# Rescheduling of the start-up loads, first-tile routing logits, x1-row reloads and DVE order in the fused macaron kernel

A Trainium2 kernel in raw Bass, reviewed for correctness before it was run.

## The reference

~~~python
import numpy as np
import jax
import jax.numpy as jnp
def _softmax(x, axis=-1):
    return jax.nn.softmax(x, axis=axis)
def _gelu(x):
    return jax.nn.gelu(x, approximate=True)
def _silu(x):
    return jax.nn.silu(x)
def _sigmoid(x):
    return jax.nn.sigmoid(x)
def _layernorm(x, axis=-1, eps=1e-05):
    m = jnp.mean(x, axis=axis, keepdims=True)
    v = jnp.var(x, axis=axis, keepdims=True)
    return (x - m) / jnp.sqrt(v + eps)
def _scatter_add(tgt, idx, src, axis=0):
    return tgt.at[idx].add(src)
def _segment_sum(src, seg, n):
    return jax.ops.segment_sum(src, seg, n)
kernel_name = 'mk_macaron_d1_jaxref_r8_12f43a'
def setup_inputs(seed: int=0):
    np.random.seed(seed)
    _w = jnp.asarray
    def _L0_attn_setup():
        import jax, jax.numpy as jnp
        import numpy as np
        def _rope_cos_sin(m, d, dtype=jnp.float32):
            i = jnp.arange(d // 2, dtype=dtype)
            theta = jnp.power(jnp.asarray(10000.0, dtype), -2.0 * (i - 1.0) / d)
            pos = jnp.arange(m, dtype=dtype)
            ang = pos[:, None] * theta[None, :]
            return (jnp.cos(ang), jnp.sin(ang))
        def _rotate(t, cos, sin):
            te = t[..., 0::2]
            to = t[..., 1::2]
            re = te * cos + to * sin
            ro = -te * sin + to * cos
            return jnp.stack((re, ro), axis=-1).reshape(t.shape)
        key = jax.random.key(seed)
        k1, k2, k3, k4 = jax.random.split(key, 4)
        b, m, d = (4, 256, 128)
        scale = 1.0 / np.sqrt(d)
        return {'x': jax.random.normal(k1, (b, m, d), dtype=jnp.float32), 'w_q': jax.random.normal(k2, (d, d), dtype=jnp.float32) * scale, 'w_k': jax.random.normal(k3, (d, d), dtype=jnp.float32) * scale, 'w_v': jax.random.normal(k4, (d, d), dtype=jnp.float32) * scale}
    _L0_attn_in = _L0_attn_setup()
    def _L0_ffn_setup():
        import jax, jax.numpy as jnp
        import numpy as np
        from jax import lax
        DIM = 128
        INTER = 64
        N_EXPERTS = 16
        TOPK = 4
        ROUTE_SCALE = 2.5
        VOCAB = 4000
        def _silu_and_mul(gu):
            gate, up = jnp.split(gu, 2, axis=-1)
            return jax.nn.silu(gate) * up
        key = jax.random.key(seed)
        ks = jax.random.split(key, 8)
        x = jax.random.normal(ks[0], (2, 64, DIM), dtype=jnp.float32)
        input_ids = jax.random.randint(ks[1], (2, 64), 0, VOCAB)
        s = 0.02
        gate_w = jax.random.normal(ks[2], (N_EXPERTS, DIM), dtype=jnp.float32) * s
        gate_b = jax.random.normal(ks[3], (N_EXPERTS,), dtype=jnp.float32) * s
        w13 = jax.random.normal(ks[4], (N_EXPERTS, 2 * INTER, DIM), dtype=jnp.float32) * s
        w2 = jax.random.normal(ks[5], (N_EXPERTS, DIM, INTER), dtype=jnp.float32) * s
        w13_s = jax.random.normal(ks[6], (2 * INTER, DIM), dtype=jnp.float32) * s
        w2_s = jax.random.normal(ks[7], (DIM, INTER), dtype=jnp.float32) * s
        return {'x': x, 'input_ids': input_ids, 'gate_w': gate_w, 'gate_b': gate_b, 'w13': w13, 'w2': w2, 'w13_s': w13_s, 'w2_s': w2_s}
    _L0_ffn_in = _L0_ffn_setup()
    _d = {'L0_attn_x': _L0_attn_in['x'], 'L0_attn_w_q': _L0_attn_in['w_q'], 'L0_attn_w_k': _L0_attn_in['w_k'], 'L0_attn_w_v': _L0_attn_in['w_v'], 'L0_ffn_input_ids': _L0_ffn_in['input_ids'], 'L0_ffn_gate_w': _L0_ffn_in['gate_w'], 'L0_ffn_gate_b': _L0_ffn_in['gate_b'], 'L0_ffn_w13': _L0_ffn_in['w13'], 'L0_ffn_w2': _L0_ffn_in['w2'], 'L0_ffn_w13_s': _L0_ffn_in['w13_s'], 'L0_ffn_w2_s': _L0_ffn_in['w2_s']}
    _x0 = _d['L0_attn_x']
    _d['L0_attn_x'] = jax.random.normal(jax.random.fold_in(jax.random.key(seed), 1), (8, 1024, 128), dtype=_x0.dtype)
    del _x0
    return _d
def reference(L0_attn_x, L0_attn_w_q, L0_attn_w_k, L0_attn_w_v, L0_ffn_input_ids, L0_ffn_gate_w, L0_ffn_gate_b, L0_ffn_w13, L0_ffn_w2, L0_ffn_w13_s, L0_ffn_w2_s):
    def _L0_attn_ref(x, w_q, w_k, w_v):
        import jax, jax.numpy as jnp
        import numpy as np
        def _rope_cos_sin(m, d, dtype=jnp.float32):
            i = jnp.arange(d // 2, dtype=dtype)
            theta = jnp.power(jnp.asarray(10000.0, dtype), -2.0 * (i - 1.0) / d)
            pos = jnp.arange(m, dtype=dtype)
            ang = pos[:, None] * theta[None, :]
            return (jnp.cos(ang), jnp.sin(ang))
        def _rotate(t, cos, sin):
            te = t[..., 0::2]
            to = t[..., 1::2]
            re = te * cos + to * sin
            ro = -te * sin + to * cos
            return jnp.stack((re, ro), axis=-1).reshape(t.shape)
        b, m, d = x.shape
        q = jnp.einsum('bmd,ed->bme', x, w_q)
        k = jnp.einsum('bmd,ed->bme', x, w_k)
        v = jnp.einsum('bmd,ed->bme', x, w_v)
        cos, sin = _rope_cos_sin(m, d, x.dtype)
        q_rot = _rotate(q, cos, sin)
        k_rot = _rotate(k, cos, sin)
        scores = jnp.einsum('bqd,bkd->bqk', q_rot, k_rot) / jnp.sqrt(jnp.asarray(d, x.dtype))
        causal = jnp.tril(jnp.ones((m, m), dtype=bool))
        scores = jnp.where(causal[None], scores, jnp.asarray(-jnp.inf, scores.dtype))
        attn = jax.nn.softmax(scores, axis=-1)
        return jnp.einsum('bqk,bkd->bqd', attn, v)
    def _L0_ffn_ref(x, input_ids, gate_w, gate_b, w13, w2, w13_s, w2_s):
        import jax, jax.numpy as jnp
        import numpy as np
        from jax import lax
        DIM = 128
        INTER = 64
        N_EXPERTS = 16
        TOPK = 4
        ROUTE_SCALE = 2.5
        VOCAB = 4000
        def _silu_and_mul(gu):
            gate, up = jnp.split(gu, 2, axis=-1)
            return jax.nn.silu(gate) * up
        B, S, D = x.shape
        xt = x.reshape(-1, D)
        T = xt.shape[0]
        scores = jax.nn.sigmoid(xt.astype(jnp.float32) @ gate_w.T)
        biased = scores + gate_b
        _, idx = lax.top_k(biased, TOPK)
        w = jnp.take_along_axis(scores, idx, axis=-1)
        w = w / jnp.sum(w, axis=-1, keepdims=True)
        w = w * ROUTE_SCALE
        comb = jnp.zeros((T, N_EXPERTS), jnp.float32)
        comb = comb.at[jnp.arange(T)[:, None], idx].add(w)
        comb = comb.astype(x.dtype)
        def expert_body(y, args):
            w13_e, w2_e, c_e = args
            h = _silu_and_mul(xt @ w13_e.T)
            return (y + c_e[:, None] * (h @ w2_e.T), None)
        y, _ = lax.scan(expert_body, jnp.zeros_like(xt), (w13, w2, comb.T))
        y = y + _silu_and_mul(xt @ w13_s.T) @ w2_s.T
        return y.astype(x.dtype).reshape(B, S, D)
    x = L0_attn_x
    x = x + 0.5 * _L0_ffn_ref(_layernorm(x, axis=-1), L0_ffn_input_ids, L0_ffn_gate_w, L0_ffn_gate_b, L0_ffn_w13, L0_ffn_w2, L0_ffn_w13_s, L0_ffn_w2_s)
    x = x + _L0_attn_ref(_layernorm(x, axis=-1), L0_attn_w_q, L0_attn_w_k, L0_attn_w_v)
    x = x + 0.5 * _L0_ffn_ref(_layernorm(x, axis=-1), L0_ffn_input_ids, L0_ffn_gate_w, L0_ffn_gate_b, L0_ffn_w13, L0_ffn_w2, L0_ffn_w13_s, L0_ffn_w2_s)
    return x
_drawn_inputs = setup_inputs
def setup_inputs(seed=0):
    import zlib
    import numpy as np
    out = dict(_drawn_inputs(seed))
    spreads = {}
    factors = {'L0_ffn_gate_w': 8.0,
     'L0_ffn_gate_b': 8.0,
     'L0_ffn_w13': 8.0,
     'L0_ffn_w2': 8.0,
     'L0_ffn_w13_s': 8.0,
     'L0_ffn_w2_s': 8.0}
    for name, (base, spread) in spreads.items():
        noise = np.random.default_rng([zlib.crc32(name.encode()), seed]).standard_normal(out[name].shape)
        drawn = base * np.exp(spread * noise) if base else spread * noise
        out[name] = jnp.asarray(drawn.astype(out[name].dtype))
    for name, factor in factors.items():
        out[name] = (out[name] * factor).astype(out[name].dtype)
    return out
~~~

## The kernel before

This version passed the check below.

Parts that the change does not touch are left out, as marked.

~~~python
from contextlib import ExitStack
import numpy as np
import concourse.bass as bass
from concourse import mybir
P = 128
B, M, D = 8, 1024, 128
INTER, NEXP, TOPK = 64, 16, 4
ROUTE_SCALE = 2.5
EPS = 1e-5
TILE = 512
NB = TILE // P
TILES = B * M // TILE
PAIRS = NEXP * INTER // P
UNITS = PAIRS + 1
QB = M // P
SCORE_SCALE = float(1.0 / np.sqrt(np.float32(D)))
MASKED = -3.0e38
SENTINEL, TAKEN = -3.0e38, 3.0e38
TINY = 1.0e-30
ROUTE = 13
PT_CHUNKS = 12
RING = 4
TURNS = TILES // RING
F32 = mybir.dt.float32
F32R = mybir.dt.float32r
ALU = mybir.AluOpType
ACT = mybir.ActivationFunctionType
AX_X = mybir.AxisListType.X
G_BANK, U_BANK, YT_BANK, Y_BANK, T_BANK = (0, 1), (2, 3), 4, (5, 6), 7
PT_BANK, O_BANK, M_BANK = 4, 6, (5, 7)
SPREAD_BANK = 4, 5, 4, 4
START_U_BANK = 2, 3, 6
STEP_ITEMS = [[("xnT", 0), ("xnT", 1)], [("qk", 0), ("qk", 1)], [("v", 0), ("v", 1)], [("qk", 2), ("v", 2)],
              [("qk", 3), ("probT", 4)], [("probT", 5)], [("probT", 6), ("v", 3)], [("probT", 7)]]
SLOTS = [item for step in STEP_ITEMS for item in step]
HI_STEP = {3: 0, 4: 1, 6: 2, 7: 3}
TURNED = 2
XS_BANK = 5, 3
PACK_BANK = 1
LAST_BANK = 5, 7
FIRST_ITEMS = [[("qk", 0), ("xnT", 1)], [], [("qk", 1)], [], [], [("v", 0)], [("qk", 2)], [], []]
FIRST_BANK = {("xnT", 0): 7, ("qk", 0): 4, ("xnT", 1): 7, ("qk", 1): 7, ("v", 0): 7, ("qk", 2): 5, ("v", 1): 7,
              ("qk", 3): 5, ("v", 2): 7, ("v", 3): 3}
FIRST_SIN, FIRST_ADD = {2: 0, 4: 1}, {3: 0, 5: 1}
FIRST_HI = {5: 0, 7: 1}
FIRST_XN = [[], [], [0, 1], [2], [3, 4], [5], [6], [7], []]
XNT_STEP = 6
# ... lines 48 to 53 left out
QK = 4
ROPE_BUFS = 2
LAG = 3
ROPE_TILES = range(4, 10)
COMB_PAIRS = (0, 1), (1, 2), (2, 4), (4, 6), (6, PAIRS)
SPREAD = 4
SWAP_GROUP = 3
EVEN_ROWS = 4,
ON_DVE = 2
AHEAD = 3
WARM = 16, 5
G = P // NB
TURN_DMAS = 16 * NB
ROW_DMAS = 16 * NB
TURN_AHEAD = 4
ROOT_D = float(np.sqrt(np.float32(D)))
MEAN_SCALE, DEV_SCALE = -1.0 / (D * ROOT_D), 1.0 / ROOT_D
def macaron(nc, x, x_t, w13T, w2T, wqkvT, gwT, gate_b, ident_d, mask_d, cos_d, sin_d, comb_d, x1_d, x1_rows,
            x2_d, stat_d, out_t):
    x_v = x.rearrange("b (n p) d -> p (b n) d", p=P)
    with ExitStack() as ctx:
        def sb(name, shape, dt=F32):
            return ctx.enter_context(nc.sbuf_tensor(name, shape, dt))
        def sem(name):
            return ctx.enter_context(nc.semaphore(name))
        bank = ctx.enter_context(nc.psum_tensor("bank", [P, 8, 512], F32))
        X = sb("X", [P, (B + 1) * QB, D])
# ... lines 81 to 213 left out
        xl_done = sem("xl_done")
        logits_ready = sem("logits_ready")
        logitsT_ready = sem("logitsT_ready")
        logitsT_copied = sem("logitsT_copied")
        gsilu_done = sem("gsilu_done")
        route_step = sem("route_step")
# ... lines 220 to 238 left out
        turn_written = sem("turn_written")
        x_done = sem("x_done")
        a_stats_done = sem("a_stats_done")
        a_mv_done = sem("a_mv_done")
# ... lines 243 to 297 left out
        def end_Y(a):
            return bank[:, (Y_BANK[1], T_BANK)[a], end_cols(a)]
        def end_G(a):
            return bank[:, (G_BANK[1], YT_BANK)[a], end_cols(a)]
# ... lines 302 to 318 left out
        def stats_count(T, base):
            return T - (13 if base else -1)
        def means_count(T, base):
            return T - (7 if base else 3)
        block = ctx.enter_context(nc.Block())
        @block.sync
        def _(sp):
            def load(dst, src, s):
                sp.dma_start(dst, src).then_inc(s, 16)
            load(X[:, 0:NB, :], x_v[:, 0:NB, :], x_loaded[0])
            load(ident[:], ident_d, gate_loaded)
            load(gw_f[:], gwT, gate_loaded)
            load(gb[:], gate_b, gate_loaded)
            load(w13_f[:, early[0], :], w13T[:, early[0], :], w13_loaded[0])
            load(X[:, NB:2 * NB, :], x_v[:, NB:2 * NB, :], x_loaded[1])
            load(w13_f[:, early[1], :], w13T[:, early[1], :], w13_loaded[1])
            load(X[:, 2 * NB:3 * NB, :], x_v[:, 2 * NB:3 * NB, :], x_loaded[2])
            load(w13_f[:, early[2], :], w13T[:, early[2], :], w13_loaded[2])
            load(w2_f, w2T, w2_loaded)
            load(X[:, 3 * NB:4 * NB, :], x_v[:, 3 * NB:4 * NB, :], x_loaded[3])
            for r in range(RING):
                load(xT[r], x_t[:, TILE * r:TILE * (r + 1)], xT_moved[r])
            def load_x(T, q):
                sp.dma_start(X[:, tile_blocks(T), :], x_v[:, tile_blocks(T), :]).then_inc(x_next[q], 16)
            load_x(RING, 0)
            load_x(RING + 1, 1)
            load(wqkv_f, wqkvT, attn_loaded)
            def store_x1(T, r):
                sp.wait_ge(xr_done, T + 1)
                sp.dma_start(x1_d[:, bass.ds(TILE * T, TILE)], xT[r]).then_inc(xT_moved[r], 16)
            def load_xT(T, r, turn):
                sp.wait_ge(xT_moved[r], 32 * turn)
                sp.dma_start(xT[r], x_t[:, bass.ds(TILE * T, TILE)]).then_inc(xT_moved[r], 16)
            def comb_rows(T, q, first=0, base=0, ahead=True, swap=None, store_behind=None, x_tile=None):
                sp.wait_ge(combT_done, T + 1)
                sp.dma_start(comb_d[q].rearrange("e (a t) -> a e t", a=NB), combT[q][:]).then_inc(comb_written, 16)
# ... lines 355 to 358 left out
                for g, (j0, j1) in enumerate(COMB_PAIRS):
# ... lines 360 to 363 left out
                    for a in range(2 if j0 >= first else 0):
                        sp.dma_start(comb_b[q][a * INTER:(a + 1) * INTER, j0:j1, :],
                                     src[a:a + 1, j0:j1, :].to_broadcast([INTER, j1 - j0, TILE])
                                     ).then_inc(comb_loaded[q][g], 16)
                if ahead:
                    wait(sp, xs_done, scaled_count(T + 1, base))
                    sp.dma_start(rows[:], comb_d[q, NEXP:NEXP + 2, :].rearrange("(a e) t -> a e t", a=1
# ... lines 371 to 375 left out
            def write_x1_rows(T, src):
                sp.wait_ge(turn_done, T + 1)
                wait(sp, turn_written, turned_count(T))
                sp.dma_start(x1_rows[T], src).then_inc(turn_written, 16)
            def load_x1_rows(T):
                sp.wait_ge(turn_written, turned_count(T + 1))
                wait(sp, x_done, ROW_DMAS * T)
                for a in range(NB):
                    sp.dma_start(X[G * a:G * (a + 1), tile_blocks(T), :],
                                 x1_rows[T, :, P * a:P * (a + 1)].rearrange("(i r) x -> r i x", i=NB)).then_inc(x_done, 16)
            def write_x2(T, src):
                sp.wait_ge(turn_done, T + TILES + 1)
# ... lines 388 to 395 left out
            def ffn_first():
                comb_rows(0, 0, SPREAD)
                comb_rows(1, 1)
                for T in range(2, TILES):
                    comb_rows(T, T % 2, 0, 0, T + 2 < TILES, 0 if T == TILES - 1 else None, store_x1,
                              T + 4 if T + 4 < TILES else None)
                    if T + 2 < TILES:
                        sp.wait_ge(turn_done, T - 1)
                        load_xT(T + 2, (T + 2) % RING, (T + 2) // RING)
                    if T in ROPE_TILES:
                        dst, src = ((mask, mask_d), (cos, cos_d), (sin, sin_d))[(T - ROPE_TILES[0]) // 2]
                        half = (slice(None), T % 2) if dst is not mask else (slice(None), slice((M + P) // 2 * (T % 2), (M + P) // 2 * (T % 2 + 1)))
                        load(dst[half], src[half], rope_loaded)
                    if T == TILES - 1:
                        swap_halves(0, 1)
                    write_x1_rows(T - 2, turned[T % 2])
                    if T >= NB:
                        load_x1_rows(T - NB)
                store_x1(TILES - 2, RING - 2)
                swap_halves(0, 2)
                write_x1_rows(TILES - 2, a_turned[0])
                swap_halves(0, 3)
                store_x1(TILES - 1, RING - 1)
            def ffn_second():
                comb_rows(TILES, 0, 0, TILES)
                sp.wait_ge(scores_ready, B * QB)
                sp.wait_ge(a_xs_done, 2 * (B - TURNED + 1))
                load_x2(2, 2)
                load_x2(3, 3)
                comb_rows(TILES + 1, 1, 0, TILES)
                for T in range(TURN_AHEAD, TILES):
                    write_x2(T, turned[T % 2])
                    comb_rows(TILES + T - 2, T % 2, 0, TILES, True, None, store)
                    sp.wait_ge(xT_moved[T % RING], 16 * (T // RING + 2 * TURNS))
                    load_x2(T, T % RING)
                for T in range(2 * TILES - 2, 2 * TILES):
                    comb_rows(T, T % 2, 0, TILES, False, None, store)
# ... lines 433 to 438 left out
            def swap_halves(b, n):
                s = n % ROPE_BUFS
                sp.wait_ge(qk_copied, QK * b + n + 1)
                for a in range(2):
                    sp.dma_start(qk_x[s][a * INTER:(a + 1) * INTER, :],
                                 qk_f[s][(1 - a) * INTER:(2 - a) * INTER, :]).then_inc(qk_swapped[s], 16)
            def attn_rows(b, n):
                sp.dma_start(a_rows[n], stat_d[2 * n:2 * n + 2, :].rearrange("(a e) t -> a e t", a=1
                                                                             ).to_broadcast([P, 2, TILE])
                             ).then_inc(a_rows_loaded[n], 16)
            def attn_batch(b):
                swap_halves(b + 1, 0)
                swap_halves(b + 1, 1)
                if isinstance(b, int) and b == 0:
                    write_x1_rows(TILES - 1, a_turned[1])
                    load_x1_rows(TILES - 4)
                    load_x1_rows(TILES - 3)
                    for r in range(RING):
                        sp.wait_ge(xT_moved[r], 32 * TURNS)
                else:
                    sp.wait_ge(a_xs_done, 2 * b)
                if isinstance(b, int) and b + TURNED == B:
                    sp.wait_ge(turn_written, turned_count(TILES + 2))
                    sp.dma_start(a_xT, x2_d[:, 0:M]).then_inc(a_xT_loaded, 16)
                else:
                    sp.dma_start(a_xT, x1_d[:, bass.ds(M * (b + TURNED), M)]).then_inc(a_xT_loaded, 16)
                sp.wait_ge(a_packT_done, b + 1)
                sp.dma_start(stat_d.rearrange("e (n t) -> (e n) t", n=NB), packT[:]).then_inc(a_stat_written, 16)
                sp.wait_ge(a_stat_written, 16 * (b + 1))
                attn_rows(b, 0)
                swap_halves(b + 1, 2)
                attn_rows(b, 1)
                swap_halves(b + 1, 3)
                if isinstance(b, int) and b == 0:
                    load_x1_rows(TILES - 2)
                    load_x1_rows(TILES - 1)
                if isinstance(b, int) and b >= B - 3:
                    for a in range(2):
# ... lines 477 to 489 left out
        def _(pool):
# ... lines 491 to 540 left out
            def ffn_tile(base, turn, c, first_batch=None):
                T, q = RING * turn + c, c % 2
                last, t = False, None
                if isinstance(T, int):
                    t = T - base
                    last = t == TILES - 1
                ahead = t is None or t + 2 < TILES
                for j in range(UNITS):
                    g, k = (q + j) % 2, j % 3
# ... lines 550 to 569 left out
                    elif j == 2 and (t is None or t + 3 < TILES):
                        ffn_rows(T + 3, 1 - q, base)
                    if j == 3 and ahead:
                        ffn_center(T + 2, base, turn + (c + 2) // RING, (c + 2) % RING)
            def ffn(base):
# ... lines 575 to 652 left out
            def rope_low(b, p, n):
                pool.wait_ge(qkT_h_done, QK * b + n + 1)
                low_half(qkT_l[p][:, qk_part(n), qk_cols(n)], rot[n % ROPE_BUFS][:], qkT_h[p][:, qk_part(n), qk_cols(n)],
                         qkT_l_done)
            def attn_prep(b, p, center=True, ahead=True):
                rope_sin(b, 0)
                rope_add(b, 0)
# ... lines 660 to 669 left out
                if center:
                    attn_center(b + 1, 1)
                if ahead:
                    attn_pack(b + 2)
                rope_low(b, p, 2)
# ... lines 675 to 692 left out
        def _(act):
# ... lines 694 to 704 left out
            def opening_xh(T, q):
                act.wait_ge(xnT_ready, opening_count(T))
                copy(xh[q][:], bank[:, T_BANK, :]).then_inc(xh_done, 1)
            def ffn_xh(T, q, base):
                act.wait_ge(gate_ready, UNITS * (T - 1))
                act.wait_ge(xs_done, scaled_count(T, base))
                copy(xh[q][:], bank[:, T_BANK, :]).then_inc(xh_done, 1)
            def ffn_means(T, Tx, q, part, base):
                act.wait_ge(mv_done, ln_count(T - 1, base))
                for n in (2 * part, 2 * part + 1):
                    x = row_block(Tx, n) if base else raw_block(Tx, n)
                    ins = nc.scalar.activation(unused[:, n, :, :], x, ACT.Identity, scale=MEAN_SCALE, accum_out=mv[:, NB * q + n, 0:1])
                if part:
                    ins.then_inc(means_done, 1)
            def ffn_vars(T, Tx, q, part, base):
                act.wait_ge(means_done, means_count(T, base))
                for n in (2 * part, 2 * part + 1):
                    x = row_block(Tx, n) if base else raw_block(Tx, n)
                    ins = nc.scalar.activation(unused[:, n, :, :], x, ACT.Square, bias=mv[:, NB * q + n, 0:1], scale=DEV_SCALE,
                                               accum_out=mv[:, NB * q + n, 1:2])
                if part:
                    ins.then_inc(mv_done, 1)
            def ffn_logitsT(T, base):
                act.wait_ge(logitsT_ready, T + 1)
                for n in range(NB):
                    ins = copy(logitsT[2 * NEXP * n:2 * NEXP * (n + 1), :], bank[0:2 * NEXP, T_BANK, n * P:(n + 1) * P])
                ins.then_inc(logitsT_copied, 1)
            def ffn_exp_neg(T):
                act.wait_ge(route_step, ROUTE * T + 1)
                nc.scalar.activation(gsilu, logit0, ACT.Exp, scale=-1.0).then_inc(gsilu_done, 1)
            def ffn_gsilu(T):
                act.wait_ge(route_step, ROUTE * T + 3)
                nc.scalar.activation(gsilu, logit[:], ACT.Silu).then_inc(gsilu_done, 1)
            def ffn_silu(T, q, j):
                g = (q + j) % 2
                act.wait_ge(gate_ready, UNITS * T + j + 1)
                if isinstance(T, int) and T == 0 and j < SPREAD:
                    nc.scalar.activation(silu_s[:, j, :], bank[:, G_BANK[g], :], ACT.Silu).then_inc(silu_done, 1)
                elif j < PAIRS:
                    nc.scalar.activation(bank[:, G_BANK[g], :], bank[:, G_BANK[g], :], ACT.Silu).then_inc(silu_done, 1)
# ... lines 745 to 779 left out
            def ffn_tile(base, turn, c, first_batch=None):
# ... lines 781 to 785 left out
                start = first and base == 0
                ahead = t is None or t + 2 < TILES
                for j in range(UNITS):
                    if first_batch == 1 and j >= 1:
                        for item in FIRST_ITEMS[j - 1]:
                            attn_item(item, 0, 0, True)
                        if j in FIRST_HI:
                            attn_hi(FIRST_HI[j], 0, 0)
# ... lines 794 to 799 left out
                    if j >= NB and j < PAIRS and (t is None or t + TURN_AHEAD < TILES):
                        if j == NB and not base:
                            act.wait_ge(x_next[q], 16 * (2 * turn + c // 2 + 1))
                        (ffn_means if j < NB + 2 else ffn_vars)(T + TURN_AHEAD, T + TURN_AHEAD - base, q, j % 2, base)
                    if j == (PAIRS if start else PAIRS - 1) and ahead:
                        ffn_xh(T + 2, q, base)
                    if j >= (2 if start else 1):
# ... lines 807 to 817 left out
                    if first_batch == 0 and j == XNT_STEP + 1:
                        attn_item(("xnT", 0), 0, 0, True)
                    if first_batch == 1:
                        for n in FIRST_XN[j]:
                            attn_xn(1, n)
            def ffn(base):
# ... lines 824 to 857 left out
                T = base + TILES - 1
# ... lines 859 to 865 left out
                if start:
                    attn_item(("qk", 3), 0, 0, True)
                    nc.scalar.activation(table[:, 0:1], X[:, B * QB, 0:1], ACT.Exp)
                    attn_exp(0, 0, 0)
            def attn_item(item, b, p, prologue=False):
                kind, n = item
                m = m_bank(item, prologue)
# ... lines 873 to 917 left out
            def ffn_prep(i):
                T = TILES
# ... lines 920 to 923 left out
                elif i == 7:
                    attn_xh(B, 1)
                    nc.scalar.activation(table[:, 1:2], X[:, B * QB, 0:1], ACT.Silu)
            def attn_batch(b, p, first=False, last=False, ahead=True):
                for i in range(QB):
                    before, after = ([], []) if last else step_items(i)
# ... lines 930 to 933 left out
                    for item in before:
                        attn_item(item, b + 1, 1 - p)
                    if i == 0:
                        if not first and not last:
# ... lines 938 to 947 left out
                    for item in after:
                        attn_item(item, b + 1, 1 - p)
                    if first and i in (0, 1):
                        attn_hi(i + 2, 0, 0)
                    if ahead and i == 1:
                        attn_packT(b)
                    if i in HI_STEP and not last:
# ... lines 955 to 967 left out
        def _(dve):
# ... lines 969 to 978 left out
            def ln_apply(blocks, first_block, done, at=0):
# ... lines 980 to 982 left out
                ins.then_inc(done, 1)
            def ffn_xl(T, q, m=T_BANK):
                dve.wait_ge(xh_done, T + 1)
                nc.vector.tensor_tensor(xl[q][:], bank[:, m, :], xh[q][:].bitcast(F32),
                                        ALU.subtract).then_inc(xl_done, 1)
            def ffn_scale(T, base):
                dve.wait_ge(xc_done, scaled_count(T, base))
                dve.wait_ge(combT_done, T)
                nc.vector.tensor_tensor(bank[:, T_BANK, :], xc, rows[:, 1, :], ALU.mult).then_inc(xs_done, 1)
            def ffn_logits_turn(T, base):
                if base and T == base:
                    dve.wait_ge(logitsT_ready, T + 1)
                    for a in range(NB):
                        ins = nc.vector.transpose(logits[G * a:G * (a + 1), :], bank[0:G, T_BANK, a * P:(a + 1) * P])
                    ins.then_inc(logits_ready, 1)
                else:
                    dve.wait_ge(logitsT_copied, logitsT_count(T, base))
                    nc.vector.transpose(logits[:], logitsT[:]).then_inc(logits_ready, 1)
            def ffn_logit0(T):
                dve.wait_ge(logits_ready, T + 1)
                nc.vector.reduce_sum(logit0, logits[:].rearrange("p (n a e) -> p n e a", n=NB, a=2),
                                     AX_X).then_inc(route_step, 1)
            def ffn_away0(T):
                dve.wait_ge(route_step, ROUTE * T + 1)
                nc.vector.tensor_scalar(away0[:], logit0, 0.0, 4 * TINY, ALU.is_ge, ALU.mult).then_inc(route_step, 1)
            def ffn_logit(T):
                dve.wait_ge(route_step, ROUTE * T + 2)
                nc.vector.scalar_tensor_tensor(logit[:], away0[:], -2 * TINY, logit0, ALU.add, ALU.add).then_inc(route_step, 1)
            def ffn_denominator(T):
                dve.wait_ge(gsilu_done, T + 1)
                nc.vector.tensor_scalar_add(logit[:], gsilu, 1.0).then_inc(route_step, 3)
# ... lines 1014 to 1053 left out
            def ffn_comb(T):
                dve.wait_ge(route_step, ROUTE * T + 12)
                wait(dve, combT_done, T)
                nc.vector.scalar_tensor_tensor(comb[:, :, 0:NEXP], wsel, ROUTE_SCALE,
                                               rsum[:].rearrange("p (n e) -> p n e", e=1).to_broadcast([P, NB, NEXP]),
                                               ALU.mult, ALU.mult).then_inc(route_step, 1)
            def ffn_combT(T, q, ahead, base):
                dve.wait_ge(route_step, ROUTE * (T + 1))
                if ahead:
                    dve.wait_ge(rstd_done, pool_count(T + 2, base))
                    dve.wait_ge(neg_mean_done, pool_count(T + 2, base))
                wait(dve, comb_written, 16 * (T - 1))
                nc.vector.transpose(combT[q][:], comb[:].rearrange("p n e -> p (n e)")).then_inc(combT_done, 1)
            def ffn_weighted(T, q, j):
# ... lines 1068 to 1075 left out
                nc.vector.tensor_tensor(weighted[j % 2], bank[:, G_BANK[(q + j) % 2], :], comb_b[q][:, j, :],
                                        ALU.mult).then_inc(weighted_done, 1)
            def ffn_h(T, q, j):
                g = (q + j) % 2
                wait(dve, h_lo_done, UNITS * T + j - 1)
# ... lines 1081 to 1089 left out
            def end_hs():
                for a in range(2):
                    dve.wait_ge(end_silu, a + 1)
                    G = end_G(a)
# ... lines 1094 to 1141 left out
            def ffn_tile(base, turn, c, first_batch=None):
# ... lines 1143 to 1150 left out
                if start:
                    for j in range(2):
                        ffn_weighted(T, q, j)
                        ffn_h(T, q, j)
                    ffn_xl(N, 1 - q)
                    dve.wait_ge(x_loaded[3], 16)
                    ffn_stats(L, Lx, 1 - q)
                    ffn_weighted(T, q, 2)
# ... lines 1159 to 1161 left out
                    ffn_mv(L, 1 - q)
                    ffn_h(T, q, 2)
                    ffn_logits_turn(N, base)
                    ffn_logit0(N)
# ... lines 1166 to 1168 left out
                    ffn_recip(N)
                    ffn_h(T, q, 3)
                    ffn_score(N)
                    ffn_bias(N)
# ... lines 1173 to 1177 left out
                    ffn_mark(N)
                    ffn_h(T, q, 4)
                    ffn_weights(N)
                    for j in range(5, PAIRS):
                        ffn_weighted(T, q, j)
                        if j == 5:
                            ffn_combT(N, 1 - q, True, base)
                        ffn_h(T, q, j)
                    ffn_scale(T + 2, base)
                    ffn_h(T, q, PAIRS)
                    ffn_xl(T + 2, q)
                    return
                if last:
                    for j in range(PAIRS):
                        ffn_weighted(T, q, j)
                        ffn_h(T, q, j)
                        if j == 4:
                            residual(T - 1, back)
# ... lines 1196 to 1199 left out
                    if base:
# ... lines 1201 to 1203 left out
                        return
                    ffn_h(T, q, PAIRS)
                    ffn_h_lo(T, q, PAIRS - 1, h_lo_done)
                    ffn_h_lo(T, q, PAIRS, h_lo_done)
# ... lines 1208 to 1212 left out
                for j in range(PAIRS):
                    step = j - late
                    ffn_weighted(T, q, j)
                    if j == 0 and first_batch == 0:
                        attn_ln(0, 2)
                    elif j == 0 and first:
                        ffn_mv(L, 1 - q)
                    if step == 1:
                        ffn_logit0(N)
                    elif step == 2:
                        ffn_recip(N)
                    elif step == 3:
                        ffn_take(N)
                        ffn_taken(N)
                        ffn_mark(N)
                    elif step == 4:
                        ffn_rsum(N)
                        ffn_comb(N)
                    if j == NB + 2 and t + 2 < TILES:
                        ffn_scale(T + 2, base)
                    elif j == PAIRS - 1 and base and t + TURN_AHEAD < TILES:
                        turn_x2(t + TURN_AHEAD, turned[q])
                    elif j == PAIRS - 1 and not base and not first:
                        ffn_turn(T - 1, back)
                    ffn_h(T, q, j)
                    if step == 0:
                        ffn_logits_turn(N, base)
                    elif step == 1:
                        ffn_away0(N)
                        ffn_logit(N)
                    elif step == 2:
                        ffn_score(N)
                        ffn_bias(N)
                        ffn_biased(N)
                        ffn_max(N)
                    elif step == 3:
                        ffn_wsel(N)
                        ffn_wsum(N)
                    elif step == 4:
                        ffn_combT(N, 1 - q, t + 3 < TILES, base)
                    if j == NB + 1 and not first:
                        residual(T - 1, back)
                    if first_batch == 0 and j > NB:
# ... lines 1256 to 1258 left out
                        elif j == NB + 1:
                            dve.wait_ge(x_done, ROW_DMAS * 4)
                        attn_ln(1, j - NB - 1)
                    if T == TILES - 3 and j == NB + 1:
                        dve.wait_ge(x_done, ROW_DMAS * 2)
                        attn_ln(0, 0)
                if t + 2 < TILES:
                    ffn_xl(T + 2, q)
                if first_batch == 0:
                    attn_item(("xnT", 0), 0, 0, True)
                ffn_h(T, q, PAIRS)
                if T == TILES - 3:
                    attn_ln(0, 1)
                    attn_stats(0)
            def ffn_start():
                dve.wait_ge(x_loaded[0], 16)
                ffn_stats(0, 0, 0)
                ffn_stats_wait(0)
# ... lines 1277 to 1279 left out
                for a in range(2):
                    dve.wait_ge(first_rstd, a + 1)
                    ln_apply(NB // 2, NB // 2 * a, first_xn, NB // 2 * a)
                dve.wait_ge(x_loaded[1], 16)
                ffn_stats(1, 1, 1)
                ffn_stats_wait(1)
                ffn_mv(1, 1)
                ffn_xl(0, 0)
                dve.wait_ge(x_loaded[2], 16)
                ffn_stats(2, 2, 0)
                ffn_stats_wait(2)
# ... lines 1291 to 1327 left out
                ffn_rsum(T)
                ffn_comb(T)
            def ffn(base):
                start, turn = base == 0, base // RING
                if start:
                    ffn_start()
                ffn_tile(base, turn, 0)
                for t in range(1, TILES - LAG):
                    ffn_tile(base, turn + t // RING, t % RING)
                ffn_tile(base, turn + TURNS - 1, 1)
                ffn_tile(base, turn + TURNS - 1, 2, 0 if start else None)
                if start:
                    dve.wait_ge(rope_loaded, 16 * len(ROPE_TILES))
                ffn_tile(base, turn + TURNS - 1, 3, 1 if start else None)
                if start:
                    residual(TILES - 1, RING - 1)
                    dve.wait_ge(scores_ready, 1)
                    attn_max(0, 0)
                    attn_item(("v", 1), 0, 0, True)
                    attn_item(("qk", 3), 0, 0, True)
                else:
                    end_residual()
            def attn_item(item, b, p, prologue=False):
                kind, n = item
                m = m_bank(item, prologue)
                if kind == "xnT":
                    dve.wait_ge(a_xh_done, 2 * b + n + 1)
                    nc.vector.tensor_tensor(xl_half[n][:], bank[:, m, :], xh_half[n][:].bitcast(F32),
                                            ALU.subtract).then_inc(a_xl_done, 1)
                elif kind == "qk":
                    s = n % ROPE_BUFS
                    dve.wait_ge(qk_copied, QK * b + n + 1)
                    wait(dve, rot_done, QK * b + n - ROPE_BUFS + 1)
                    nc.vector.tensor_tensor(rope_c[s][:], bank[:, m, :], cos[:, qk_part(n), qk_cols(n)],
# ... lines 1362 to 1407 left out
            def ffn_prep(i):
                T = TILES
# ... lines 1410 to 1428 left out
            def attn_start(j):
                for item in FIRST_ITEMS[j - 1] if j else []:
                    attn_item(item, 0, 0, True)
                if j == 2:
                    dve.wait_ge(x_done, ROW_DMAS * 6)
                if j in (2, 4):
                    attn_ln(2, j // 2 - 1)
# ... lines 1436 to 1439 left out
            def attn_batch(b, p, first, last, ahead):
                for i in range(QB):
                    if i + 1 < QB or not last:
                        dve.wait_ge(scores_ready, QB * b + i + 2)
                    if i == QB - 1 and ahead:
                        attn_stats(b + 3)
                        dve.wait_ge(a_rstd_done, b + 3)
# ... lines 1447 to 1456 left out
                    if first and i == 0:
                        attn_item(("v", 2), 0, 0, True)
                    if first and i == 0:
                        attn_item(("xnT", 0), b + 1, 1 - p)
                        attn_item(("v", 3), 0, 0, True)
                    elif not last and i == 0:
                        attn_scale(b + 1, 0)
# ... lines 1464 to 1466 left out
                        attn_residual(b - 1, 1 - p, QB - 1)
                    if last and i >= 1:
                        ffn_prep(i)
                    elif not last:
                        if i == 0 and not first:
                            attn_xl(b + 1, 0)
                        if i == 1 and not first:
                            attn_scale(b + 1, 1)
                        if i == 2 and not first:
                            attn_xl(b + 1, 1)
                        for item in sum(step_items(i), []):
                            if item != ("xnT", 0) and (first or item[0] != "xnT"):
                                attn_item(item, b + 1, 1 - p)
                    if first and i == 1:
                        ffn_turn(TILES - 1, RING - 1)
                    if first and i >= QB - 3:
                        dve.wait_ge(x_done, ROW_DMAS * (TILES if i == QB - 1 else TILES - 4))
                    if i >= QB - 3 and ahead:
                        attn_ln(b + 3, i - (QB - 3))
                    if isinstance(b, int) and B - 3 <= b < B - 1 and i in (4, 6):
                        a = i // 2 - 2
                        turn_x2(2 * (b - B + 3) + a, a_turned[a])
            ffn(0)
            attn_batch(0, 0, True, False, True)
            with dve.Fori(0, B // 2 - 2) as k:
                attn_batch(2 * k + 1, 1, False, False, True)
                attn_batch(2 * k + 2, 0, False, False, True)
            attn_batch(B - 3, 1, False, False, True)
            attn_batch(B - 2, 0, False, False, False)
            attn_batch(B - 1, 1, False, True, False)
            attn_rrow(B - 1, 1, QB - 1)
            dve.wait_ge(combT_done, TILES + 1)
# ... lines 1499 to 1503 left out
        def _(pe):
# ... lines 1505 to 1571 left out
            def ffn_xnT(T):
# ... lines 1573 to 1575 left out
                for n in range(NB):
                    if T == 0 and n % 2 == 0:
                        pe.wait_ge(first_xn, n // 2 + 1)
                    ins = nc.tensor.transpose(block_cols(T_BANK, n), xn[:, n, :], ident[:])
                ins.then_inc(xnT_ready, 1)
            def ffn_logitsT(T, q):
                pe.wait_ge(xl_done, T + 1)
                mm(bank[0:2 * NEXP, T_BANK, :], gw_hl[:], xh[q][:], True, False)
                mm(bank[0:NEXP, T_BANK, :], gw_hl[:, 0:NEXP], xl[q][:], False, True).then_inc(logitsT_ready, 1)
            def ffn_up(T, q, j, T_next):
                g, c = (q + j) % 2, j % 2
# ... lines 1587 to 1637 left out
            def ffn(base):
# ... lines 1639 to 1650 left out
                T = base + TILES - 1
# ... lines 1652 to 1701 left out
            def bank_free(item):
# ... lines 1703 to 1719 left out
                else:
                    pe.wait_ge(v_done, n + 1)
            def attn_item(item, b, p, prologue=False):
                kind, n = item
                m = m_bank(item, prologue)
# ... lines 1725 to 1800 left out
            def ffn_prep(i):
                T = TILES
# ... lines 1803 to 1807 left out
            def attn_packT(b):
                pe.wait_ge(a_rstd_done, b + TURNED + 1)
                nc.tensor.transpose(bank[0:4 * NB, PACK_BANK, 0:P], pack[:].rearrange("p h k n -> p (h k n)"),
                                    ident[:]).then_inc(a_pack_ready, 1)
            def attn_batch(b, p, first=False, last=False, ahead=True):
                for i in range(QB):
                    if i + 1 < QB and not (first and i == 0):
# ... lines 1815 to 1879 left out
def kernel(**inputs):
# ... lines 1881 to 1895 left out
    arrays = {
        "x": a["L0_attn_x"], "x_t": x_t, "w13T": w13T, "w2T": w2T, "wqkvT": wqkvT, "gwT": a["L0_ffn_gate_w"].T,
        "gate_b": np.tile(a["L0_ffn_gate_b"].reshape(1, NEXP), (P, 1)),
# ... lines 1899 to 1902 left out
    args = [nc.dram_tensor(k, v.shape, mybir.dt.from_np(v.dtype), kind="ExternalInput").ap() for k, v in arrays.items()]
    args.append(nc.dram_tensor("comb_rows", (2, G, TILE), F32, kind="Internal").ap())
    args.append(nc.dram_tensor("x1_t", (D, B * M), F32, kind="Internal").ap())
    args.append(nc.dram_tensor("x1_rows", (TILES, P, TILE), F32, kind="Internal").ap())
    args.append(nc.dram_tensor("x2_t", (D, B * M), F32, kind="Internal").ap())
    args.append(nc.dram_tensor("stat_rows", (4, TILE), F32, kind="Internal").ap())
    args.append(nc.dram_tensor("out_x_t", (D, B * M), F32, kind="ExternalOutput").ap())
# ... lines 1910 to 1914 left out
~~~

## The change

The change shortens the critical path at the kernel's opening and at the handover from the first FFN to attention. For tile 0 the logits are split: ACT copies only the upper two column groups to `logitsT`, while DVE transposes the lower two straight out of PSUM. On SP, the third X tile is loaded earlier and the x1 rows of tiles 12 and 13 are reloaded before attention begins, so that DVE's wait for all rows can move into batch 1. On DVE, `ffn_h` goes ahead of `ffn_scale` and the turns, and `("v", 1)` goes ahead of the last residual.

~~~diff
--- before.py
+++ after.py
@@ -330,10 +330,10 @@
             load(gw_f[:], gwT, gate_loaded)
             load(gb[:], gate_b, gate_loaded)
             load(w13_f[:, early[0], :], w13T[:, early[0], :], w13_loaded[0])
             load(X[:, NB:2 * NB, :], x_v[:, NB:2 * NB, :], x_loaded[1])
+            load(X[:, 2 * NB:3 * NB, :], x_v[:, 2 * NB:3 * NB, :], x_loaded[2])
             load(w13_f[:, early[1], :], w13T[:, early[1], :], w13_loaded[1])
-            load(X[:, 2 * NB:3 * NB, :], x_v[:, 2 * NB:3 * NB, :], x_loaded[2])
             load(w13_f[:, early[2], :], w13T[:, early[2], :], w13_loaded[2])
             load(w2_f, w2T, w2_loaded)
             load(X[:, 3 * NB:4 * NB, :], x_v[:, 3 * NB:4 * NB, :], x_loaded[3])
             for r in range(RING):
@@ -410,11 +410,14 @@
                         swap_halves(0, 1)
                     write_x1_rows(T - 2, turned[T % 2])
                     if T >= NB:
                         load_x1_rows(T - NB)
+                    if T == TILES - 1:
+                        load_x1_rows(TILES - 4)
                 store_x1(TILES - 2, RING - 2)
                 swap_halves(0, 2)
                 write_x1_rows(TILES - 2, a_turned[0])
+                load_x1_rows(TILES - 3)
                 swap_halves(0, 3)
                 store_x1(TILES - 1, RING - 1)
             def ffn_second():
                 comb_rows(TILES, 0, 0, TILES)
@@ -450,10 +453,8 @@
                 swap_halves(b + 1, 0)
                 swap_halves(b + 1, 1)
                 if isinstance(b, int) and b == 0:
                     write_x1_rows(TILES - 1, a_turned[1])
-                    load_x1_rows(TILES - 4)
-                    load_x1_rows(TILES - 3)
                     for r in range(RING):
                         sp.wait_ge(xT_moved[r], 32 * TURNS)
                 else:
                     sp.wait_ge(a_xs_done, 2 * b)
@@ -725,9 +726,9 @@
                 if part:
                     ins.then_inc(mv_done, 1)
             def ffn_logitsT(T, base):
                 act.wait_ge(logitsT_ready, T + 1)
-                for n in range(NB):
+                for n in range(0 if T != 0 else NB // 2, NB):
                     ins = copy(logitsT[2 * NEXP * n:2 * NEXP * (n + 1), :], bank[0:2 * NEXP, T_BANK, n * P:(n + 1) * P])
                 ins.then_inc(logitsT_copied, 1)
             def ffn_exp_neg(T):
                 act.wait_ge(route_step, ROUTE * T + 1)
@@ -994,8 +995,14 @@
                     dve.wait_ge(logitsT_ready, T + 1)
                     for a in range(NB):
                         ins = nc.vector.transpose(logits[G * a:G * (a + 1), :], bank[0:G, T_BANK, a * P:(a + 1) * P])
                     ins.then_inc(logits_ready, 1)
+                elif T == 0:
+                    dve.wait_ge(logitsT_ready, 1)
+                    for a in range(NB // 2):
+                        nc.vector.transpose(logits[G * a:G * (a + 1), :], bank[0:G, T_BANK, a * P:(a + 1) * P])
+                    dve.wait_ge(logitsT_copied, 1)
+                    nc.vector.transpose(logits[P // 2:P, :], logitsT[P // 2:P, :]).then_inc(logits_ready, 1)
                 else:
                     dve.wait_ge(logitsT_copied, logitsT_count(T, base))
                     nc.vector.transpose(logits[:], logitsT[:]).then_inc(logits_ready, 1)
             def ffn_logit0(T):
@@ -1227,15 +1234,15 @@
                         ffn_mark(N)
                     elif step == 4:
                         ffn_rsum(N)
                         ffn_comb(N)
+                    ffn_h(T, q, j)
                     if j == NB + 2 and t + 2 < TILES:
                         ffn_scale(T + 2, base)
                     elif j == PAIRS - 1 and base and t + TURN_AHEAD < TILES:
                         turn_x2(t + TURN_AHEAD, turned[q])
                     elif j == PAIRS - 1 and not base and not first:
                         ffn_turn(T - 1, back)
-                    ffn_h(T, q, j)
                     if step == 0:
                         ffn_logits_turn(N, base)
                     elif step == 1:
                         ffn_away0(N)
@@ -1339,12 +1346,12 @@
                 if start:
                     dve.wait_ge(rope_loaded, 16 * len(ROPE_TILES))
                 ffn_tile(base, turn + TURNS - 1, 3, 1 if start else None)
                 if start:
+                    attn_item(("v", 1), 0, 0, True)
                     residual(TILES - 1, RING - 1)
                     dve.wait_ge(scores_ready, 1)
                     attn_max(0, 0)
-                    attn_item(("v", 1), 0, 0, True)
                     attn_item(("qk", 3), 0, 0, True)
                 else:
                     end_residual()
             def attn_item(item, b, p, prologue=False):
@@ -1478,10 +1485,10 @@
                             if item != ("xnT", 0) and (first or item[0] != "xnT"):
                                 attn_item(item, b + 1, 1 - p)
                     if first and i == 1:
                         ffn_turn(TILES - 1, RING - 1)
-                    if first and i >= QB - 3:
-                        dve.wait_ge(x_done, ROW_DMAS * (TILES if i == QB - 1 else TILES - 4))
+                    if i == QB - 3 and ahead:
+                        dve.wait_ge(x_done, ROW_DMAS * (TILES - 4 if first else TILES))
                     if i >= QB - 3 and ahead:
                         attn_ln(b + 3, i - (QB - 3))
                     if isinstance(b, int) and B - 3 <= b < B - 1 and i in (4, 6):
                         a = i // 2 - 2
~~~

## The check

The check is the build for the chip, then a run in the instruction-level simulator with its race detector on. The run must end, and the outputs must be finite and agree with the reference within bounds. The ways it can end:

A. it passes
B. a data race: two accesses to the same memory (SBUF, PSUM or DRAM) that nothing orders, a PSUM bank conflict among them
C. a semaphore race: a wait that different increments can meet, or an increment or clear that is not ordered with a wait and can change what the wait sees
D. deadlock or hang: instructions wait on each other for ever, whether the build finds the cycle, the simulator stops, or the run times out
E. NaN or inf turns up in an output or on the way
F. wrong values: finite, but they differ from the reference by more than the check allows
G. a read of memory that was never written or still holds another tile's data, or an access out of bounds
H. the build refuses the kernel: no space, an operand or instruction that the hardware rules do not allow, or a check of the builder such as low-precision accumulation
I. the chip stops the program with an error

## The review, before the run

**Tile 0 logits: the riskiest part.** Previously ACT alone read `bank[0:32, T_BANK, :]`, and DVE transposed the SBUF copy after `logitsT_copied`. Now both engines start from the same PE increment.
- ACT executes `act.wait_ge(logitsT_ready, T + 1)`, then copies n = 2 and 3, which are columns 256–511 of partitions 0–31.
- DVE executes `dve.wait_ge(logitsT_ready, 1)`, then transposes a = 0 and 1, which are columns 0–255 of partitions 0–31.

DVE's `dve.wait_ge(logitsT_copied, 1)` comes only after those two transposes. ACT waits for nothing from DVE. Two engines therefore access bank 7, quadrant 0, with no order between them.

The columns are disjoint, but that does not help. The Trainium skill's PSUM page says collisions go by bank and 32-partition quadrant, with ScalarE reads against VectorE reads included. Older code keeps this rule: DVE's "qk" item waits on `qk_copied` before reading a bank that ACT only reads. The end phase also gives its two halves different banks (`end_G`, `end_Y`). The `base and T == base` branch is safe because DVE does all four transposes itself.

**Next writer of T_BANK.** `opening_xh` shows that the opening tiles pass through `T_BANK`, so PE's `ffn_xnT(1)` overwrites it after the tile 0 logits. Its waits are not shown and the diff does not touch PE. If they use `logitsT_copied`, which used to cover every reader, DVE's two direct reads are now uncovered. ACT also signals after two copies instead of four. This is a second possible race in the same place.

**Values and initialisation.** G = 32 = 2·NEXP, so the block transposes give the same `logits` rows. `logitsT[0:64]` is unwritten for tile 0, but only `[64:128]` is read. Tile 1 writes all of it. For tile 0 `logitsT_copied` still rises once, and `logits_ready` rises once.

**`T != 0` on ACT.** T is always a Python int there: ACT calls `ffn_tile` from a Python `range` or with constants. The comparison selects the full range for every tile but 0, which is right.

**x1 reloads.**
- `load_x1_rows(12)` needs write 12, which `write_x1_rows(13)` has already awaited.
- `load_x1_rows(13)` follows `write_x1_rows(14)`, which awaits write 13.
- `x_done` is awaited at 64·T before each load, so loads stay serial and 768 can only mean tiles 0–11.
- Raw reads of X tiles 12 and 13 precede their own FFN tiles, hence `turn_done` 14 and 15. This is safe.

**DVE `x_done` wait.** Batch 0 normalises batch 3, which is tiles 6 and 7, and 12 tiles cover it. Batch 1 first touches tiles 8 and 9 at i = 5, after waiting for 64·16. Later trips repeat a wait that is already met. Loads 14 and 15 are issued in SP's batch 0, so there is no cycle.

**`ffn_h` before `ffn_scale` and the turns.** `ffn_h(6)` needs `h_lo_done` for unit 4, and `ffn_h(7)` needs it for unit 5. ACT feeds both before its j = 7 `ffn_xh(T + 2)`, which is what needs `xs_done`. No cycle is visible. SP's `turn_done` waits are for earlier tiles' turns.

**`("v", 1)` before `residual(TILES - 1)`.** Its bank is 7, while tile 15's Y bank is 6. A deadlock would need PE to place v1 behind something that waits on that residual. The visible banks do not suggest it.

**Start-up load order.** `x_loaded[2]` and `w13_loaded[1]` are separate semaphores, so the swap is safe.

The place that deserves least trust is the `elif T == 0` branch of `ffn_logits_turn`, together with ACT's shortened `ffn_logitsT`.

A 0.20, B 0.66, C 0.02, D 0.05, E 0.01, F 0.01, G 0.01, H 0.03, I 0.01

Forecast: B.

## The result

The version failed with a data race.

~~~text
PsumBankConflict: PSUM bank conflict (core 0): DVE READ(bank) and the earlier Activation READ(bank) both use PSUM bank 7, partitions 0-31, and nothing orders them: the earlier instruction is Activation instruction #7 and engine DVE is only synchronized with Activation instructions through #4. Two engines may not access one 2048-byte PSUM bank within the same 32-partition quadrant at the same time, reads included and whether or not their bytes overlap (here partitions 0-31 on Activation and 0-31 on DVE): the bank is one single-ported RAM per partition and the hardware does not arbitrate. On trn2 the NEFF runs to completion and NRT reports TRAINIUM_NC_ERROR_TYPE_PSUM_COLLISION (NRT_EXEC_COMPLETED_WITH_ERR, code 1004), a colliding read can return corrupted data and a colliding Activation or DVE write is mostly dropped; measured for every pairing of a PE write, an Activation read or write and a DVE read or write in one block, clean across quadrants and across banks. Order the two with a semaphore wait, or put them on different banks. (neuron-cc's scheduler fences such pairs, in a pass concourse does not run; Tile serializes the accesses to each PSUM bank.)
Prior Instruction I-2233 : ACT Activation out=[dt.float32@logitsT_set+12288:[[128, 32], [1, 128]]] in=[dt.float32@bank_set+3968:[[4096, 32], [1, 128]], 0, 1, 0] func=ActivationFunctionType.Copy  update:S[logitsT_copied]++1
Current Instruction I-5067 : DVE StreamTranspose wait:S[logitsT_ready]>=1 out=[dt.float32@logits_set:[[128, 32], [1, 128]]] in=[dt.float32@bank_set+3584:[[4096, 32], [1, 128]]] 
~~~

## The repair

A later version passed the same check. Against the failing version:

~~~diff
--- before.py
+++ after.py
@@ -721,19 +721,19 @@
                 act.wait_ge(means_done, means_count(T, base))
                 for n in (2 * part, 2 * part + 1):
                     x = row_block(Tx, n) if base else raw_block(Tx, n)
                     ins = nc.scalar.activation(unused[:, n, :, :], x, ACT.Square, bias=mv[:, NB * q + n, 0:1], scale=DEV_SCALE,
                                                accum_out=mv[:, NB * q + n, 1:2])
                 if part:
                     ins.then_inc(mv_done, 1)
             def ffn_logitsT(T, base):
                 act.wait_ge(logitsT_ready, T + 1)
-                for n in range(0 if T != 0 else NB // 2, NB):
+                for n in range(NB):
                     ins = copy(logitsT[2 * NEXP * n:2 * NEXP * (n + 1), :], bank[0:2 * NEXP, T_BANK, n * P:(n + 1) * P])
                 ins.then_inc(logitsT_copied, 1)
             def ffn_exp_neg(T):
                 act.wait_ge(route_step, ROUTE * T + 1)
                 nc.scalar.activation(gsilu, logit0, ACT.Exp, scale=-1.0).then_inc(gsilu_done, 1)
             def ffn_gsilu(T):
                 act.wait_ge(route_step, ROUTE * T + 3)
                 nc.scalar.activation(gsilu, logit[:], ACT.Silu).then_inc(gsilu_done, 1)
             def ffn_silu(T, q, j):
@@ -990,24 +990,18 @@
                 dve.wait_ge(xc_done, scaled_count(T, base))
                 dve.wait_ge(combT_done, T)
                 nc.vector.tensor_tensor(bank[:, T_BANK, :], xc, rows[:, 1, :], ALU.mult).then_inc(xs_done, 1)
             def ffn_logits_turn(T, base):
                 if base and T == base:
                     dve.wait_ge(logitsT_ready, T + 1)
                     for a in range(NB):
                         ins = nc.vector.transpose(logits[G * a:G * (a + 1), :], bank[0:G, T_BANK, a * P:(a + 1) * P])
                     ins.then_inc(logits_ready, 1)
-                elif T == 0:
-                    dve.wait_ge(logitsT_ready, 1)
-                    for a in range(NB // 2):
-                        nc.vector.transpose(logits[G * a:G * (a + 1), :], bank[0:G, T_BANK, a * P:(a + 1) * P])
-                    dve.wait_ge(logitsT_copied, 1)
-                    nc.vector.transpose(logits[P // 2:P, :], logitsT[P // 2:P, :]).then_inc(logits_ready, 1)
                 else:
                     dve.wait_ge(logitsT_copied, logitsT_count(T, base))
                     nc.vector.transpose(logits[:], logitsT[:]).then_inc(logits_ready, 1)
             def ffn_logit0(T):
                 dve.wait_ge(logits_ready, T + 1)
                 nc.vector.reduce_sum(logit0, logits[:].rearrange("p (n a e) -> p n e a", n=NB, a=2),
                                      AX_X).then_inc(route_step, 1)
             def ffn_away0(T):
                 dve.wait_ge(route_step, ROUTE * T + 1)
~~~

## Which parts matter

Each of these was run through the same check:

- only the part of the repair at lines 730 to 730 (from `for n in range(0 if T != 0 else NB // 2, NB):`) of the failing version: failed with a data race, as before
- only the part of the repair at lines 999 to 1004 (from `elif T == 0:`) of the failing version: read memory that it had not written, or went out of bounds ("RuntimeError: Attempt to read data for sbuf tensor logitsT (id: 50) accessed memory that's partially uninitialized")

## Why

**The fault.** For tile 0 the failing version lets two engines read the routing logits out of PSUM after one signal. ACT runs `act.wait_ge(logitsT_ready, T + 1)`, which is a wait for 1, and then `for n in range(0 if T != 0 else NB // 2, NB):`. With NB = 4 that is n = 2 and n = 3. DVE takes the branch `elif T == 0:`, runs `dve.wait_ge(logitsT_ready, 1)`, and transposes `bank[0:G, T_BANK, a * P:(a + 1) * P]` for a = 0 and a = 1. PE's one increment releases both engines.

Nothing orders them after that. DVE's `dve.wait_ge(logitsT_copied, 1)` stands in the code after both PSUM transposes, so it does not protect them. `ffn_logitsT` on ACT waits for nothing that these transposes signal.

**The message in numbers.** T_BANK is 7 and a bank holds 512 fp32 columns, so bank 7 starts at element 3584.
- ACT reads `bank_set+3968`, which is 3584 + 384, the columns of n = 3.
- It writes `logitsT_set+12288`, which is 96 × 128, so row 96. That is n = 3 again, and this copy carries the `logitsT_copied` increment.
- DVE reads `bank_set+3584`, which is column 0, so a = 0.

The columns are 384–511 against 0–127, which do not overlap. Both accesses cover partitions 0–31 of bank 7, and the rule is per bank and quadrant, reads included. The tool says that DVE is synchronised with Activation instructions only through #4, while this copy is #7.

**The repair.** Deleting lines 999 to 1004 removes the collision. Tile 0 then falls to the `else` branch, where DVE waits on `logitsT_copied` and transposes the SBUF tile `logitsT`. DVE no longer reads bank 7 at this step, so no pair of reads is left to order. This is a cure and not a way round the check.

Line 730 goes with it. The `else` branch reads all of `logitsT[:]`, so ACT must again copy all four column groups.

The two partial runs decide this division:
- Line 730 alone failed with a data race as before. ACT then copies all four groups, but DVE still reads the bank without an order.
- Lines 999 to 1004 alone ended in a read of partially uninitialised `logitsT`. ACT still copied only n = 2 and 3, so rows 0–63 were never written for tile 0 while DVE read all 128 rows.

Line 730 is therefore not the cure for the race, but without it the cure is incomplete.

**What has nothing to do with it.** The repair leaves the rest of the change in place, and the repaired version passed. That covers the order of the opening loads, the earlier `load_x1_rows` calls, `ffn_h` ahead of `ffn_scale` and the turns, `("v", 1)` ahead of the residual, and the moved `x_done` wait.

**What is not settled.** Keeping the split and placing DVE's wait on `logitsT_copied` before its PSUM transposes would order this pair; not run. In either form of the split, PE's next write to bank 7 would also have to wait for DVE's reads. The PE waits concerned are left out above, and no run shows whether that was a second race. No run shows the values that the split would have produced.

## On a chip

Yes, whenever the two reads overlap in time, which nothing prevents since one increment releases both engines. The Trainium skill's PSUM page reports that a ScalarE read against a VectorE read in one bank and quadrant raises `PSUM_COLLISION` on trn2 even at disjoint columns: the run ends with status 1004 and colliding reads mostly return wrong data, here the logits that route tile 0. No chip run of this kernel is shown.

## The review in hindsight

The review forecast B and named the cause. The deciding step was to set both engines' waits side by side, see that each starts from `logitsT_ready`, and note that `dve.wait_ge(logitsT_copied, 1)` "comes only after those two transposes". It then refused the comfort of disjoint columns because the rule goes by bank and quadrant. The tool's message names one pair of those reads.

Its initialisation line was also exact: `logitsT[0:64]` is unwritten for tile 0 and only the upper half is read. The second partial run shows what happens once the whole tile is read instead.

One step was firmer than the text allows. The review cites the "qk" item as a bank "that ACT only reads", but the printed code shows the waits of DVE and SP on `qk_copied`, not ACT's side. The forecast did not rest on it. Its second suspicion, PE's next write to `T_BANK`, is neither confirmed nor refuted by any run.

## What to carry to other kernels

When work on one PSUM tile is split between ScalarE and VectorE, compare bank and 32-partition quadrant and not columns: two reads of disjoint columns in one bank and quadrant still conflict when nothing orders them. Find the wait that orders the two engines and check that it stands before the second engine's first PSUM access, not merely before its use of the first engine's SBUF result. When such a split is undone, undo the producer and the consumer together: here one half alone left the race, and the other half alone left rows of the SBUF tile unwritten.
